# A change to a kernel

A Trainium2 kernel in raw Bass. Each change is traced through the code before it is run; then its result is given, and at the end why.

## The inputs

From the reference program:

~~~python
kernel_name = 'mk_perceiver_d2_seqx_r4_f9fba0'
~~~

The reference program's inputs, by name, type and shape:

~~~text
x: float32 [1, 256, 512]
ctx_2048: float32 [1, 4096, 512]
L0_xattn_Wq: float32 [512, 2048]
L0_xattn_Wk: float32 [512, 2048]
L0_xattn_Wv: float32 [512, 2048]
L0_xattn_Wo: float32 [2048, 512]
L0_attn_W_qkv: float32 [512, 1536]
L0_attn_W_out: float32 [512, 512]
L0_attn_b_out: float32 [512]
L0_ffn_W_up: float32 [512, 512]
L0_ffn_W_down: float32 [512, 512]
L0_ffn_W_gate: float32 [8, 512]
L0_ffn_W_expert: float32 [512, 512]
L1_xattn_W_qkv: float32 [1536, 512]
L1_xattn_W_o: float32 [512, 512]
L1_xattn_beta_q: float32 []
L1_xattn_beta_k: float32 []
L1_xattn_gate: float32 []
L1_xattn_log_tau: float32 []
L1_attn_W_qkv: float32 [512, 1536]
L1_attn_b_qkv: float32 [1536]
L1_attn_W_proj: float32 [512, 512]
L1_attn_b_proj: float32 [512]
L1_ffn_router_w: float32 [64, 512]
L1_ffn_w1: float32 [64, 192, 512]
L1_ffn_v1: float32 [64, 192, 512]
L1_ffn_w2: float32 [64, 192, 512]
~~~

## The kernel

This version passes the check below. Parts that the changes do not touch are left out, as marked.

~~~python
from contextlib import ExitStack
import numpy as np
import concourse.bass as bass
from concourse import mybir
F32 = mybir.dt.float32
F32R = mybir.dt.float32r
BF16 = mybir.dt.bfloat16
U32 = mybir.dt.uint32
ALU = mybir.AluOpType
ACT = mybir.ActivationFunctionType
AX = mybir.AxisListType
P = 128
T, D = 256, 512
TT, DT = T // P, D // P
# ... lines 15 to 19 left out
XH, XHD = 16, 128
SH, SHD = 16, 32
NE0 = 8
CLIP = 54
E, TOPK, FF, CAP = 64, 8, 192, 64
PAIRS = E // 2
HT = 2 * FF // P
# ... lines 27 to 31 left out
NH = XH * NCH
def matmuls(e, dst, terms):
    for n, (lhs, rhs) in enumerate(terms):
        last = e.matmul(dst, lhs, rhs, start=(n == 0), stop=(n == len(terms) - 1))
    return last
def three_pass(pairs):
    return [t for (lh, ll), (rh, rl) in pairs for t in ((lh, rh), (ll, rh), (lh, rl))]
class Steps:
    def __init__(self, sem):
        self.sem, self.count = sem, 0
    def done(self, instruction):
        self.count += 1
        instruction.then_inc(self.sem, 1)
    def wait(self, e):
        e.wait_ge(self.sem, self.count)
def build(nc, a, out):
    ctx = ExitStack()
    with ctx:
        def sems(names):
            return [ctx.enter_context(nc.semaphore(n)) for n in names.split()]
# ... lines 52 to 54 left out
        def place(offset, *specs):
            places[0] += 1
            with ExitStack() as scope:
                if offset:
                    sb(f"gap{places[0]}", [P, offset // 4], F32, scope)
                return [sb(n, shape, dt, scope) for n, shape, dt in specs]
        x = sb("x", [P, TT, D])
        xT = sb("xT", [P, DT, T])
        ident = sb("ident", [P, P])
        ones_col = sb("ones_col", [P, 1])
        half = sb("half", [P, TT])
        stats = sb("stats", [P, TT, 6])
        meanvar = sb("meanvar", [P, TT, 2])
        vareps = sb("vareps", [P, TT])
        rstd = sb("rstd", [P, TT])
        small = sb("small", [P, 8])
        flags = sb("flags", [P, 8], mybir.dt.int32)
        banks = [ctx.enter_context(nc.psum_tensor(f"bank{i}", [P, 512], F32)) for i in range(6)]
        twin = ctx.enter_context(nc.psum_tensor("bank67", [P, 1024], F32))
# ... lines 74 to 80 stand in the diff
            e.memset(half[:], -0.5).then_inc(consts_set, 1)
            e.wait_ge(consts_set, 1)
            e.affine_select(out=ident[:], in_=ident[:], compare_op=ALU.not_equal, fill=1.0, base=0,
                            pattern=[[-1, P]], channel_multiplier=1).then_inc(consts_set, 1)
        def norm_stats(e, n, i):
            own.done(e.bn_stats(stats[:, i, :], x[:, i, :]))
            own.wait(e)
            own.done(e.bn_aggr(meanvar[:, i, :], stats[:, i, :]))
            own.wait(e)
            e.tensor_scalar(vareps[:, i:i + 1], meanvar[:, i, 1:2], EPS, None, ALU.add).then_inc(ln_var, 1)
        def norm_apply(e, n, i, xn):
            e.wait_ge(ln_rstd, TT * n + i + 1)
            e.tensor_scalar(xn[:, i, :], x[:, i, :], meanvar[:, i, 0:1], rstd[:, i:i + 1], ALU.subtract, ALU.mult).then_inc(ln_xn, 1)
        def gpsimd_norm(e, n):
            if n == 0:
                e.wait_ge(consts_set, 3)
# ... lines 97 to 99 left out
        def stay_awake(e, bank, count):
            for _ in range(count):
                e.matmul(bank[:, 0:P], ident[:], ident[:], start=True, stop=True)
        def norm_turn(e, n, i, xn, bank):
            e.wait_ge(ln_xn, TT * n + i + 1)
            for c in range(DT):
                t = e.transpose(bank[:, c * P:(c + 1) * P], xn[:, i, c * P:(c + 1) * P], ident[:])
            t.then_inc(ln_turned, 1)
        def norm_move(e, n, i, bank):
            e.wait_ge(ln_turned, TT * n + i + 1)
            e.copy(xT[:, :, i * P:(i + 1) * P], bank.rearrange("p (c t) -> p c t", c=4)).then_inc(ln_xT, 1)
        HPQ = 4
        QW = HPQ * XHD
        QUADS = XH // HPQ
        LATE = XH - HPQ
        cT_hi, cT_lo = place(0, ("cT_hi", [P, NCH, DT, CH], F32R), ("cT_lo", [P, NCH, DT, CH], F32R))
        (S, wqo_raw, wk_raw, wk_hi, wk_lo, wv_hi, wv_lo, q_hi, q_lo, k_hi, k_lo,
         mx, mrow, mxr, oT, esum_t, v_out, v_back, esum, e_hi, e_lo) = place(
# ... lines 118 to 126 left out
        ctx_raw = place(LANDING, ("ctx_raw0", [P, DT, CH], F32))
        ctx_raw += place(WORK + 2 * KVT * T, *[(f"ctx_raw{i}", [P, DT, CH], F32) for i in (1, 2)])
        v_late, k2_hi, k2_lo, e2_hi, e2_lo = place(
            WV_PLACE, ("v_late", [P, CT, 2, XHD], F32R), ("k2_hi", [P, CH], F32R), ("k2_lo", [P, CH], F32R),
            ("e2_hi", [P, CT, T], F32R), ("e2_lo", [P, CT, T], F32R))
        ones_r, = place(WORK + 4 * (KVT * T + D), ("ones_r", [P, P], F32R))
        TAIL = NH - NCH
        v_tail0, = place(WV_PLACE + 4 * CT * 2 * XHD, ("v_tail0", [P, CT, 2, XHD], F32R))
        v_tail1, = place(WORK + 4 * (KVT * T + D + DT * P), ("v_tail1", [P, CT, 2, XHD], F32R))
# ... lines 136 to 139 left out
        x_in, wqo_in, wk_in, wv_in = sems("x_in wqo_in wk_in wv_in")
        ctx_in = sems("ctx_in0 ctx_in1 ctx_in2 ctx_in3")
        half_in, = sems("half_in")
        spilled = sems("spilled0 spilled1")
        v_in = sems("v_in0 v_in1 v_in2 v_in3")
        wk_rounded, wk_split, wv_rounded, wv_split, ctx_rounded, ctx_split = sems(
            "wk_rounded wk_split wv_rounded wv_split ctx_rounded ctx_split")
        q_projected, q_rounded, q_split, k_projected, k_rounded, k_split = sems(
            "q_projected q_rounded q_split k_projected k_rounded k_split")
        scored, s_stored, max_folded, max_ready, shifted, raised, e_rounded, e_split, e_summed = sems(
            "scored s_stored max_folded max_ready shifted raised e_rounded e_split e_summed")
        v_projected, v_rounded, v_split, weighed = sems("v_projected v_rounded v_split weighed")
        o_moved, sum_folded, sum_ready, sum_inverted, y_projected, x_added = sems(
# ... lines 153 to 175 left out
        def v_ring(n):
# ... lines 177 to 193 left out
        def sync_cross(e):
# ... lines 195 to 197 left out
            def load_ctx(j):
                b, _ = landing[j]
# ... lines 200 to 209 left out
            def load_wv(g, c=0):
                to, _, _, sem, _, count = wv_piece(g, c)
# ... lines 212 to 215 left out
                e.dma_start(to, a["wv"][g, :, c, :] if g else a["wv"][g]).then_inc(sem, 16)
            def spill(u):
                g, kt = divmod(u, KVT)
                place_of, _ = v_places(u)
                sem, _ = v_spilled(u)
                e.wait_ge(v_split, u + 1)
                for_heads = v_dram[HPQ * g:HPQ * (g + 1), kt // CT, :, kt % CT, :, :].rearrange("q p l d -> p q (l d)")
                e.dma_start(for_heads, place_of[:].bitcast(F32).rearrange("p q l d -> p q (l d)")).then_inc(sem, 16)
# ... lines 224 to 262 left out
        def tensor_cross(e):
# ... lines 264 to 272 left out
            def project_k(h, j):
# ... lines 274 to 278 left out
                elif n:
                    e.wait_ge(v_split, QUADS * KVT)
                _, _, b = k_place(n)
# ... lines 282 to 288 left out
            def scores(h, j):
                n = h * NCH + j
                hi, lo, _ = k_place(n)
# ... lines 292 to 300 left out
            def project_v(u):
                g, kt = divmod(u, KVT)
                j, kk = kt // CT, slice(kt % CT * P, (kt % CT + 1) * P)
                _, b = v_places(u)
# ... lines 305 to 313 left out
            def weigh(h, j):
                n = h * NCH + j
                v, landed_v, value = v_ring(n)
                high, low = e_place(n)
                e.wait_ge(landed_v, value)
# ... lines 319 to 349 left out
            e.wait_ge(consts_set, IDENT_SET)
# ... lines 351 to 399 left out
        def scalar_cross(e):
            def round_wk(h):
# ... lines 402 to 404 left out
                e.copy(wk_hi[:], wk_raw[:]).then_inc(wk_rounded, 1)
            def round_wv(g, c=0):
                raw, hi, _, sem, value, _ = wv_piece(g, c)
                e.wait_ge(sem, value)
                if g:
                    e.wait_ge(v_projected, KVT * g)
                e.copy(hi, raw).then_inc(wv_rounded, 1)
# ... lines 412 to 416 left out
            def round_ctx(j):
                b, value = landing[j]
                for n, cs in enumerate(CTX_HALVES if j == 0 else (slice(0, DT),)):
                    if j == 0 and n == 0:
                        e.wait_ge(half_in, 16)
                    else:
                        e.wait_ge(ctx_in[b], value)
                    e.copy(cT_hi[:, j, cs], ctx_raw[b][:, cs]).then_inc(ctx_rounded, 1)
            def round_k(h, j):
                n = h * NCH + j
                hi, _, b = k_place(n)
# ... lines 428 to 430 left out
                e.copy(hi[:], banks[b][:]).then_inc(k_rounded, 1)
            def store_scores(h, j):
# ... lines 433 to 443 left out
                e.copy(S[:, j * CT:(j + 1) * CT, :].rearrange("p a t -> p (a t)"), twin[:]).then_inc(s_stored, 1)
# ... lines 445 to 449 left out
            def round_e(h, j):
# ... lines 451 to 456 left out
                e.copy(e_place(n)[0][:], S[:, j * CT:(j + 1) * CT, :]).then_inc(e_rounded, 1)
            def round_v(u):
# ... lines 459 to 462 left out
                e.copy(place_of[:, :, 0, :].bitcast(F32R), banks[b][:].rearrange("p (q d) -> p q d", q=HPQ)).then_inc(v_rounded, 1)
            def move_o(h):
# ... lines 465 to 467 left out
                e.copy(oT[:], banks[O_BANK][:, 0:T]).then_inc(o_moved, 1)
# ... lines 469 to 548 left out
            e.copy(esum_t[:], banks[SUM_BANK][:, 0:T]).then_inc(sum_folded, 1)
        def vector_cross(e):
# ... lines 551 to 553 left out
            def split_wv(g, c=0):
                raw, hi, lo, _, _, count = wv_piece(g, c)
# ... lines 556 to 561 left out
            def split_ctx(j):
                b, _ = landing[j]
# ... lines 564 to 572 left out
            def keep_max(h, j):
# ... lines 574 to 584 left out
                if j == NCH - 1:
# ... lines 586 to 588 left out
                    e.tensor_reduce(mxr[:], mx[:].rearrange("p a t -> p t a"), AX.X, ALU.max).then_inc(max_folded, 1)
# ... lines 590 to 595 left out
            def sum_e(h, j):
# ... lines 597 to 599 left out
                if j == 0:
                    if h:
                        e.wait_ge(sum_folded, h)
                    e.tensor_tensor(esum[:], Sj[:, 0:2], Sj[:, 2:4], ALU.add).then_inc(e_summed, 1)
                else:
                    for m, two in enumerate((Sj[:, 0:2], Sj[:, 2:4])):
                        e.wait_ge(e_summed, summed(h, j - 1) + m)
                        e.tensor_tensor(esum[:], esum[:], two, ALU.add).then_inc(e_summed, 1)
# ... lines 608 to 618 left out
            def fold_sum(h):
# ... lines 620 to 622 left out
                e.tensor_reduce(esum_t[:], esum[:].rearrange("p a t -> p t a"), AX.X, ALU.add).then_inc(sum_folded, 1)
# ... lines 624 to 628 left out
            def add_tile(h, i):
                e.wait_ge(y_projected, h + 1)
                e.wait_ge(sum_inverted, h + 1)
                e.scalar_tensor_tensor(x[:, i, :], banks[Y_BANKS[i]][:], small[:, i:i + 1], x[:, i, :],
                                       ALU.mult, ALU.add).then_inc(x_added, 1)
# ... lines 634 to 755 left out
        def gpsimd_cross(e):
            def load_v(n):
                h, j = divmod(n, NCH)
                buf, sem, _ = v_ring(n)
# ... lines 760 to 811 left out
        w_gate, w_router = place(WORK + 82 * KB, ("w_gate", [P, DT, NE0], F32), ("w_router", [P, DT, E], F32))
# ... lines 813 to 881 left out
        def tensor_attention(e, k):
            w, w_out, _, _, _, xn, qkT, v, q8, k8, v8, eT, _, _, _, _ = att_mem[k]
            qs, ks, vs = (q8, k8, v8) if k == 0 else (qkT[:, 0:4, :], qkT[:, 4:8, :], v)
            base = SH * k
            def scores(f, heads):
                if heads[0]:
                    e.wait_ge(as_max, base + SHG * f + 1)
                elif f:
                    e.wait_ge(as_max, base + SHG * f)
                for n in range(TT):
                    for r in heads:
                        rows = head_rows(r)
                        t = e.matmul(row_bank(r)[:, n * T:(n + 1) * T], qs[rows, f, n * P:(n + 1) * P], ks[rows, f, :], start=True, stop=True)
                t.then_inc(as_done, 1)
            def turn_maxima(f):
                if f:
                    e.wait_ge(as_raised, base + SHG * (f - 1) + 1)
# ... lines 899 to 906 left out
            def scores_turned(f):
                e.wait_ge(as_moved, 4 * k + f + 1)
                if f:
                    e.wait_ge(as_raised, base + SHG * f)
                elif k:
                    e.wait_ge(qk_moved, 4 * (k + 1))
                for kt in range(TT):
                    for r in range(SHG):
                        rows = head_rows(r)
# ... lines 916 to 922 left out
            def weigh_group(f):
                e.wait_ge(as_raised, base + SHG * (f + 1))
# ... lines 925 to 931 left out
                if f == 2:
                    e.wait_ge(as_max, base + SH)
# ... lines 934 to 965 left out
            e.wait_ge(consts_set, ATT_SET[k])
# ... lines 967 to 978 left out
            for f in range(4):
# ... lines 980 to 983 left out
                else:
                    e.wait_ge(as_max, base + SH)
# ... lines 986 to 1004 left out
        def att_mags(k):
            xn, eT = att_mem[k][5], att_mem[k][11]
            return eT[:, RING - 2:RING, :].rearrange("p a b -> p (a b)"), xn[:].rearrange("p i d -> p (i d)")
        def scalar_attention(e, k):
            _, _, _, b_qk, _, _, qkT, v, _, _, _, eT, _, _, _, sc = att_mem[k]
# ... lines 1010 to 1027 left out
            def move_maxima(f):
# ... lines 1029 to 1031 left out
                e.copy(negsT[:, f % 2, :], turned_bank(0)[:, 0:T]).then_inc(as_moved, 1)
# ... lines 1033 to 1054 left out
            if k == 0:
                scale_to_e4m3(1)
                for i in range(TT):
                    e.wait_ge(av_projected, i + 1)
                    e.copy(v[:, i, :], v_bank(k, i)).then_inc(av_moved, 1)
# ... lines 1060 to 1064 left out
        def vector_attention(e, k):
            _, _, b_out, _, b_v, xn, qkT, v, q8, k8, v8, _, inv, mx, rest, sc = att_mem[k]
            tensors = (qkT[:, 0:4, :], qkT[:, 4:8, :], v[:])
            def largest(n):
# ... lines 1069 to 1072 left out
                e.tensor_reduce(sc[:, 10 + n:11 + n], tensors[n], AX.XY, ALU.max, apply_absolute_value=True).then_inc(mag_found, 1)
# ... lines 1074 to 1091 left out
            def maxima(f, heads):
# ... lines 1093 to 1095 left out
                for r in heads:
                    e.tensor_reduce(mx[:, f % 2, :, r], row_bank(r).rearrange("p (n t) -> p n t", n=TT), AX.X, ALU.max).then_inc(as_max, 1)
# ... lines 1098 to 1120 left out
            def add_v_bias(i):
                e.wait_ge(av_projected, TT * k + i + 1)
                e.tensor_tensor(v[:, i, :], v_bank(k, i), b_v[:], ALU.add).then_inc(av_moved, 1)
# ... lines 1124 to 1137 left out
            e.wait_ge(consts_set, ATT_SET[k])
# ... lines 1139 to 1164 left out
            for i in range(TT):
                n = TT * k + i
                e.wait_ge(att_out, n + 1)
                e.tensor_tensor(x[:, i, :], OUT_OF[i][:], x[:, i, :], ALU.add).then_inc(att_added, 1)
# ... lines 1169 to 1171 left out
        def gpsimd_quantise(e):
            sc = att_mem[0][-1]
            for n in range(3):
                e.wait_ge(mag_found, n + 1)
                e.partition_all_reduce(sc[:, n:n + 1], sc[:, 10 + n:11 + n], P, bass.bass_isa.ReduceOp.max).then_inc(mag_max, 1)
        w_up, w_down, w_exp, _, hT, xn3, g3 = place(
# ... lines 1178 to 1183 left out
        up_ready, up_moved, gate_ready, gate_best, gate_neg, gate_raised = sems(
            "up_ready up_moved gate_ready gate_best gate_neg gate_raised")
        exp_ready, exp_added, down_ready, ffn_added = sems("exp_ready exp_added down_ready ffn_added")
# ... lines 1187 to 1239 left out
        def vector_ffn(e):
# ... lines 1241 to 1253 left out
            def add_expert(i):
                e.wait_ge(exp_ready, i + 1)
                e.scalar_tensor_tensor(x[:, i, :], banks[EXP_BANKS[i]][:], g3[:, 32 * i + 16:32 * i + 17], x[:, i, :],
                                       ALU.mult, ALU.add).then_inc(exp_added, 1)
            def add_shared(i):
                e.wait_ge(down_ready, i + 1)
                e.wait_ge(exp_added, i + 1)
                e.tensor_tensor(x[:, i, :], banks[4][:], x[:, i, :], ALU.add).then_inc(ffn_added, 1)
# ... lines 1262 to 1280 left out
        coef_raised, coef_ready, q4_projected, q4_rounded, q4_split = sems(
            "coef_raised coef_ready q4_projected q4_rounded q4_split")
        m_scored, m_stored, m_kept, best_max = sems("m_scored m_stored m_kept best_max")
        over_found, over_all, threshold_set, full_done0, full_done1 = sems(
            "over_found over_all threshold_set full_done0 full_done1")
        full_done = (full_done0, full_done1)
        p_raised, p_kept, p_inverted, p_turns, p_moved = sems("p_raised p_kept p_inverted p_turns p_moved")
        m_weighed, av_ready, av_turned, av_back, m_out, mem_added = sems("m_weighed av_ready av_turned av_back m_out mem_added")
# ... lines 1289 to 1392 left out
        def scalar_memory(e):
# ... lines 1394 to 1412 left out
            def av_tile(i):
                e.wait_ge(av_turned, i + 1)
                e.copy(xT[:, :, i * P:(i + 1) * P], av_bank(i).rearrange("p (c t) -> p c t", c=DT)).then_inc(av_back, 1)
            def round_q4(i):
                tok = slice(i * P, (i + 1) * P)
                e.wait_ge(q4_projected, i + 1)
                e.copy(qT_hi[:, :, tok], twin[:].rearrange("p (f t) -> p f t", f=DT)[:, :, tok]).then_inc(q4_rounded, 1)
# ... lines 1420 to 1443 left out
        def vector_memory(e):
# ... lines 1445 to 1493 left out
            def mask_tile(i):
# ... lines 1495 to 1499 left out
                own.done(e.tensor_reduce(best(i, 14), sums4[:, i, :], AX.X, ALU.add))
                own.wait(e)
                e.reciprocal(best(i, 15), best(i, 14)).then_inc(p_inverted, 1)
            def av_tile(i):
# ... lines 1504 to 1507 left out
                e.tensor_tensor(x[:, i, :], banks[4 + i][:], x[:, i, :], ALU.add).then_inc(mem_added, 1)
# ... lines 1509 to 1518 left out
        def find_coefficient(e):
            e.wait_ge(coef_raised, 1)
            own.done(e.tensor_scalar(col4(6), col4(4), 1.0, None, ALU.add))
# ... lines 1522 to 1524 left out
            own.done(e.tensor_scalar(col4(8), col4(7), -1.0, 1.0, ALU.mult, ALU.add))
            own.wait(e)
            own.done(e.tensor_tensor(col4(9), col4(8), col4(1), ALU.mult))
            own.wait(e)
            own.done(e.scalar_tensor_tensor(col4(10), col4(7), col4(0), col4(9), ALU.mult, ALU.add))
            own.wait(e)
            own.done(e.tensor_scalar(col4(11), col4(10), float(D) ** -0.5, None, ALU.mult))
            own.wait(e)
            e.wait_ge(coef_raised, 2)
            e.tensor_tensor(col4(12), col4(11), col4(5), ALU.mult).then_inc(coef_ready, 1)
        def gpsimd_memory(e):
# ... lines 1536 to 1561 stand in the diff
        sel_made, gathered, xg_moved, gates_found, gates_moved = sems("sel_made gathered xg_moved gates_found gates_moved")
# ... lines 1563 to 1576 stand in the diff
            e.wait_ge(consts_set, LOW_ONES)
            e.affine_select(out=low[:], in_=low[:], compare_op=ALU.is_gt, fill=0.0, base=0,
                            pattern=[[1, P]], channel_multiplier=-1).then_inc(consts_set, 1)
            e.iota(slot_row_i[:], pattern=[[1, CAP]], base=1, channel_multiplier=0).then_inc(consts_set, 1)
            for n, rows in enumerate(halves):
                e.wait_ge(consts_set, MASKS_SET + n + 1)
                e.iota(slot_col_i[rows], pattern=[[0, 1]], base=1, channel_multiplier=1).then_inc(consts_set, 1)
            e.wait_ge(consts_set, SLOTS_COUNTED)
# ... lines 1585 to 1590 stand in the diff
                e.dma_start(ring[p][:], a["w_moe"][p]).then_inc(moe_in[p], 16)
# ... lines 1592 to 1597 stand in the diff
            for s, rows in enumerate(halves):
                e.dma_start(slot_all[rows, 0:FIRST], by_half[s, 0:FIRST].unsqueeze(0).to_broadcast([P // 2, FIRST, T])).then_inc(slots_in, 16)
            e.wait_ge(slots_in, 32)
            for s, rows in enumerate(halves):
                e.dma_start(slot_all[rows, FIRST:], by_half[s, FIRST:].unsqueeze(0).to_broadcast([P // 2, PAIRS - FIRST, T])).then_inc(slots_in, 16)
            for p in range(N_RING, PAIRS):
                e.wait_ge(hid_down, p - N_RING + 1)
                e.dma_start(ring[p % N_RING][:], a["w_moe"][p]).then_inc(moe_in[p % N_RING], 16)
            for i in range(TT):
                e.wait_ge(y_added, i + 1)
# ... lines 1608 to 1646 stand in the diff
            def turn(p):
# ... lines 1648 to 1654 stand in the diff
            def down(p):
                w2 = ring[p % N_RING]
                e.wait_ge(hid_moved, p + 1)
                if p >= 2:
                    e.wait_ge(y_split, p - 1)
                for s, rows in enumerate(halves):
                    e.matmul(banks[Y_BANK[p % 2]][rows], hidT[:, p % 2, rows], w2[:, W2 + s * D:W2 + (s + 1) * D], start=True, stop=False)
                e.matmul(banks[Y_BANK[p % 2]][:], hidT[:, p % 2, P:2 * P], w2[:, W2 + 2 * D:], start=False, stop=True).then_inc(hid_down, 1)
            def spread_out(p):
                e.wait_ge(y_split, p + 1)
                e.wait_ge(selT_made, p + 1)
                for i in range(TT):
                    for part in (y_hi, y_lo):
                        t = e.matmul(banks[OUT_BANKS[i]][:], selT[:, p % 2, i * P:(i + 1) * P], part[:, p % 2, :],
                                     start=(p == 0 and part is y_hi), stop=(p == PAIRS - 1 and part is y_lo))
                t.then_inc(spread, 1)
            e.wait_ge(*landed["router"])
            for i in range(TT):
                stay_awake(e, banks[5], 2 + 8 * i)
                norm_turn(e, 5, i, xn6, banks[i])
                stay_awake(e, banks[4], 2)
                e.wait_ge(ln_xT, TT * 5 + i + 1)
                matmuls(e, banks[2 + i][:, 0:E],
                        [(xT[:, c, i * P:(i + 1) * P], w_router[:, c, :]) for c in range(DT)]).then_inc(routed, 1)
            e.wait_ge(consts_set, MASKS_SET)
            stay_awake(e, banks[0], 5)
            e.wait_ge(route_masked, 1)
            e.matmul(banks[0][:, 0:E], low[:], mask[:, 0, :], start=True, stop=True)
            matmuls(e, banks[0][:, E:2 * E], [(ones_m[:], mask[:, 0, :]), (low[:], mask[:, 1, :])]).then_inc(ranked, 1)
            stay_awake(e, GATHER_B, 7)
            e.wait_ge(slot_made, 1)
            for i in range(TT):
# ... lines 1687 to 1702 stand in the diff
                    spread_out(p - 2)
# ... lines 1704 to 1714 stand in the diff
                    e.wait_ge(spread, p - 1)
                e.copy(y_hi[:, p % 2, :], banks[Y_BANK[p % 2]][:]).then_inc(y_rounded, 1)
            for i in range(TT):
                norm_move(e, 5, i, banks[i][:])
                e.wait_ge(routed, i + 1)
                e.copy(logit[:, i, :], banks[2 + i][:, 0:E]).then_inc(logits_moved, 1)
                if i == 0:
                    e.wait_ge(ln_xn, TT * 6)
                    e.copy(xn_hi[:], xn6[:]).then_inc(xn_rounded, 1)
            for i in range(TT):
# ... lines 1725 to 1731 stand in the diff
                    e.wait_ge(hid_up, p + 1)
# ... lines 1733 to 1746 stand in the diff
                    e.tensor_tensor(sel[:, g % 2, i, :].rearrange("p (n s) -> p n s", s=CAP),
                                    slot[:, i, experts].unsqueeze(2).to_broadcast([P, EPP * GROUP, CAP]),
                                    slot_row[:].unsqueeze(1).to_broadcast([P, EPP * GROUP, CAP]), ALU.is_equal).then_inc(sel_made, 1)
            def move_gates(g):
# ... lines 1751 to 1759 stand in the diff
                    e.wait_ge(consts_set, SLOTS_SET)
                if p == FIRST:
                    e.wait_ge(slots_in, 64)
                if p >= 2:
                    e.wait_ge(spread, p - 1)
                e.tensor_scalar(selT[:, p % 2, :], slot_all[:, p, :], slot_col[:], None, ALU.is_equal).then_inc(selT_made, 1)
            def make_hid(p):
# ... lines 1767 to 1773 stand in the diff
                    e.wait_ge(hid_turned, p - 1)
                e.wait_ge(hid_silu, p + 1)
                e.scalar_tensor_tensor(h[:, p % 2, 0:P], up_b[:, FF:FF + P], gs[:, g % 2, n:n + 1], sa[:, p % 2, 0:P],
                                       ALU.mult, ALU.mult).then_inc(hid_made, 1)
                for s, rows in enumerate(halves):
                    e.scalar_tensor_tensor(h[rows, p % 2, P + s * REST:P + (s + 1) * REST], up_b[rows, FF + P:2 * FF],
                                           gs[rows, g % 2, n:n + 1], sa[rows, p % 2, P:FF], ALU.mult, ALU.mult).then_inc(hid_made, 1)
            def move_hid(p):
# ... lines 1782 to 1784 left out
                e.tensor_copy(hidT[:, p % 2, :], TURN_B[:, 0:2 * P]).then_inc(hid_moved, 1)
            def split_y(p):
# ... lines 1787 to 1789 left out
                e.tensor_tensor(y_lo[:, p % 2, :], banks[Y_BANK[p % 2]][:], y_hi[:, p % 2, :].bitcast(F32), ALU.subtract).then_inc(y_split, 1)
            for i in range(TT):
                e.wait_ge(logits_moved, i + 1)
                own.done(e.max(route(i, 8, 16), logit[:, i, :]))
                if i == 0:
                    e.wait_ge(xn_rounded, 1)
                    e.tensor_tensor(xn_lo[:], xn6[:], xn_hi[:].bitcast(F32), ALU.subtract).then_inc(xn_split, 1)
            own.wait(e)
            for i in range(TT):
                own.done(e.match_replace(left[:, i, :], route(i, 8, 16), logit[:, i, :], -3.0e38))
                e.tensor_scalar(route(i, 0), route(i, 8), -1.0, None, ALU.mult).then_inc(route_best, 1)
            own.wait(e)
            e.tensor_scalar(mask[:], left[:], -1.0e38, None, ALU.is_lt).then_inc(route_masked, 1)
            e.wait_ge(ranked, 1)
            e.wait_ge(route_masked, 1)
            e.scalar_tensor_tensor(slot[:].rearrange("p i n -> p (i n)"), banks[0][:, 0:TT * E], 1.0,
                                   mask[:].rearrange("p i n -> p (i n)"), ALU.add, ALU.mult).then_inc(slot_made, 1)
            e.wait_ge(slot_made, 1)
            e.wait_ge(consts_set, SLOTS_SET)
            make_sel(0)
            e.wait_ge(slot_turned, 1)
            e.tensor_copy(slotT[:], TURN_B[0:E, 0:T]).then_inc(slot_moved, 1)
            for i in range(TT):
                e.wait_ge(route_raised, i + 1)
                own.done(e.scalar_tensor_tensor(gate_w[:, i, :], raised6[:, i, :], 1.0, mask[:, i, :], ALU.mult, ALU.mult,
                                                accum_out=route(i, 1)))
# ... lines 1816 to 1822 stand in the diff
                e.scalar_tensor_tensor(low_part, gates, route(i, 2), high.bitcast(F32), ALU.mult, ALU.subtract).then_inc(route_gate, 1)
            move_gates(0)
            make_sel(1)
            for p in range(PAIRS + 1):
# ... lines 1827 to 1839 stand in the diff
            for i in range(TT):
                e.tensor_tensor(y[:, i, :], banks[OUT_BANKS[i]][:], x[:, i, :], ALU.add).then_inc(y_added, 1)
        block = ctx.enter_context(nc.Block())
        @block.tensor
        def _(e):
            tensor_cross(e)
            tensor_attention(e, 0)
            tensor_ffn(e)
            tensor_memory(e)
            tensor_attention(e, 1)
            tensor_moe(e)
        @block.vector
        def _(e):
# ... lines 1853 to 1859 left out
        def _(e):
# ... lines 1861 to 1867 left out
        def _(e):
            gpsimd_constants(e)
            gpsimd_norm(e, 0)
            gpsimd_cross(e)
            gpsimd_norm(e, 1)
            gpsimd_attention(e, 0)
            gpsimd_quantise(e)
            gpsimd_norm(e, 2)
            gpsimd_norm(e, 3)
            gpsimd_memory(e)
            gpsimd_norm(e, 4)
# ... lines 1879 to 1884 stand in the diff
            sync_attention(e, 0)
            sync_ffn(e)
            sync_memory(e)
            sync_attention(e, 1)
            sync_moe_weights(e)
            sync_moe(e)
def width_tiles(w):
    return w.reshape(DT, P, -1).transpose(1, 0, 2)
def kernel(**inputs):
    import concourse.bacc as bacc
    from concourse.bass_utils import run_bass_kernel_spmd
    i = {k: np.asarray(v) for k, v in inputs.items()}
    ctx = i["ctx_2048"][0]
    heads = lambda w: w.reshape(DT, P, XH, XHD).transpose(2, 1, 0, 3)
    up = np.concatenate([i["L1_ffn_w1"], i["L1_ffn_v1"]], axis=1).reshape(PAIRS, 2, 2 * FF, DT, P).transpose(0, 4, 1, 3, 2)
    w2 = i["L1_ffn_w2"]
    w2_main = w2[:, :P].reshape(PAIRS, 2, P, D).transpose(0, 2, 1, 3)
    moe = (up.reshape(PAIRS, P, -1), w2_main.reshape(PAIRS, P, -1), w2[:, P:].reshape(PAIRS, P, D))
    laid = {
# ... lines 1904 to 1915 left out
        "w_moe": np.concatenate(moe, axis=2),
# ... lines 1917 to 1919 left out
    for name, v in laid.items():
        v = np.ascontiguousarray(v)
        arrays[f"in_{name}"] = v
        aps[name] = nc.dram_tensor(f"in_{name}", v.shape, mybir.dt.from_np(v.dtype), kind="ExternalInput").ap()
    y = nc.dram_tensor("y_out", (T, D), F32, kind="ExternalOutput").ap()
    build(nc, aps, y.rearrange("(i p) d -> p i d", p=P))
    got = run_bass_kernel_spmd(nc, [arrays], core_ids=[0])
    return got.results[0]["y_out"].reshape(1, T, D)
~~~

## The check

Each version is built for the chip and then run in the instruction-level simulator with its race detector on. The run must end, and the outputs must be finite and agree with the reference within bounds. A version can fail by a data race, a semaphore race, a deadlock, NaN or inf, wrong values, a read of memory that it has not written, or a refusal by the build. The simulator fills memory that was never written with NaN and refuses most reads of bytes that still belong to an earlier tile.

## Change 1, to the kernel above

~~~diff
--- before.py
+++ after.py
@@ -74,7 +74,7 @@
         consts_set, = sems("consts_set")
         ln_var, ln_rstd, ln_xn, ln_turned, ln_xT, vector_step = sems("ln_var ln_rstd ln_xn ln_turned ln_xT vector_step")
         own = Steps(vector_step)
-        IDENT_SET, ATT_SET, LOW_ONES, MASKS_SET, SLOTS_COUNTED, SLOTS_SET, H_ZEROED = 4, (8, 9), 10, 12, 15, 17, 18
+        IDENT_SET, ATT_SET, LOW_ONES, MASKS_SET, SLOTS_COUNTED, SLOTS_SET, H_ZEROED, IDS_COUNTED, IDS_SET = 4, (8, 9), 10, 12, 15, 17, 18, 19, 20
         def gpsimd_constants(e):
             e.memset(ident[:], 0.0).then_inc(consts_set, 1)
             e.memset(ones_col[:], 1.0).then_inc(consts_set, 1)
@@ -1536,26 +1536,30 @@
             for i in range(TT):
                 e.wait_ge(over_found, i + 1)
                 e.partition_all_reduce(best(i, 12), best(i, 11), P, bass.bass_isa.ReduceOp.max).then_inc(over_all, 1)
-        N_RING, EPP, GROUP, FIRST = 7, 2, 4, 4
+        N_RING, EPP, GROUP, FIRST, N_ROWS = 7, 2, 4, 4, 4
         NG = PAIRS // GROUP
         UPW = DT * 2 * FF
         W2 = EPP * UPW
         WPP = W2 + 3 * D
         REST = FF - P
         ring = place(0, *[(f"w{i}", [P, WPP], F32) for i in range(N_RING)])
-        (xn6, xn_hi, xn_lo, logit, raised6, left, mask, gate_w, gate_parts, slot, slotT, slot_all, sel, xg, sa, h, hidT, gs, y_hi, y_lo, selT, y, sc6,
-         low, ones_m, slot_row, slot_col, slot_row_i, slot_col_i) = place(
+        (xn6, xn_hi, xn_lo, logit, raised6, left, mask, gate_w, gate_parts, slot, slotT, slot_all, sel, xg, rows6, xgT, sa, h, hidT, gs, y_hi, y_lo, selT, y, sc6,
+         low, ones_m, slot_row, slot_col, slot_row_i, slot_col_i, ids_i, ids) = place(
             WORK, ("xn6", [P, TT, D], F32), ("xn_hi", [P, TT, D], F32R), ("xn_lo", [P, TT, D], F32R),
-            ("logit", [P, TT, E], F32), ("raised6", [P, TT, E], F32), ("left", [P, TT, E], F32), ("mask", [P, TT, E], F32), ("gate_w", [P, TT, E], F32), ("gate_parts", [P, TT, PAIRS, 2, EPP], F32R),
+            ("logit", [P, TT, E], F32), ("raised6", [P, TT, E], F32), ("left", [P, TT, E], F32), ("mask", [P, TT, E], F32), ("gate_w", [P, TT, E], F32), ("gate_parts", [P, TT, PAIRS, 3 * EPP], F32R),
             ("slot", [P, TT, E], F32), ("slotT", [E, T], BF16), ("slot_all", [P, PAIRS, T], BF16),
-            ("sel", [P, 2, TT, GROUP * P], F32R), ("xg", [P, 2, DT, GROUP * P], F32),
+            ("sel", [P, 2, TT, GROUP * P], F32R), ("xg", [P, DT, GROUP * P], F32),
+            ("rows6", [P, N_ROWS, D], F32), ("xgT", [P, 2, DT, P], F32),
             ("sa", [P, 2, FF], F32), ("h", [P, 2, 2 * P], F32), ("hidT", [P, 2, 2 * P], F32), ("gs", [P, 2, GROUP], F32),
             ("y_hi", [P, 2, D], F32R), ("y_lo", [P, 2, D], F32R), ("selT", [P, 2, T], F32R),
             ("y", [P, TT, D], F32), ("sc6", [P, TT, 32], F32),
             ("low", [P, P], F32), ("ones_m", [P, P], F32), ("slot_row", [P, CAP], F32), ("slot_col", [P, 1], F32),
-            ("slot_row_i", [P, CAP], mybir.dt.int32), ("slot_col_i", [P, 1], mybir.dt.int32))
+            ("slot_row_i", [P, CAP], mybir.dt.int32), ("slot_col_i", [P, 1], mybir.dt.int32),
+            ("ids_i", [P, TT, PAIRS, EPP], mybir.dt.int32), ("ids", [P, 2, GROUP], U32))
         moe_in = sems(" ".join(f"moe_in{n}" for n in range(N_RING)))
-        slots_out, slots_in, y_out = sems("slots_out slots_in y_out")
+        slots_out, slots_in, y_out, rows_turned = sems("slots_out slots_in y_out rows_turned")
+        ROWS_OUT = 16 * (2 * (QUADS - 1) + 1 + TT)
+        VALUES_IN = [max(value for _, sem, value in map(v_ring, range(NH)) if sem is v_in[n]) for n in range(N_ROWS)]
         xn_rounded, xn_split, routed, logits_moved, route_best, route_raised, route_masked = sems(
             "xn_rounded xn_split routed logits_moved route_best route_raised route_masked")
         ranked, slot_made, slot_turned, slot_moved, route_gate = sems("ranked slot_made slot_turned slot_moved route_gate")
@@ -1563,14 +1567,18 @@
         hid_up, hid_silu, hid_made, hid_turned, hid_moved, hid_down = sems("hid_up hid_silu hid_made hid_turned hid_moved hid_down")
         y_rounded, y_split, selT_made, spread, y_added = sems("y_rounded y_split selT_made spread y_added")
         slots_dram = nc.dram_tensor("slots_dram", [E, T], BF16, kind="Internal").ap()
+        xn_dram = nc.dram_tensor("xn_dram", [T, D], F32, kind="Internal").ap()
         by_half = slots_dram.rearrange("(p s) t -> s p t", s=2)
         OUT_BANKS, UP_BANKS, Y_BANK = (0, 1), (2, 3), (4, 5)
         TURN_B, GATHER_B = twin[:, 0:D], twin[:, D:2 * D]
         halves = (slice(0, P // 2), slice(P // 2, P))
         def route(i, lo, hi=None):
             return sc6[:, i, lo:(hi or lo + 1)]
-        def gather_bank(g, c):
-            return GATHER_B if g or c == 0 else banks[(3, 4, 5)[c - 1]][:]
+        def gather_bank(c):
+            return GATHER_B if c == 0 else banks[(3, 4, 5)[c - 1]][:]
+        def rows_landed(p):
+            return v_in[p % N_ROWS], VALUES_IN[p % N_ROWS] + 16 * ((p - GROUP) // N_ROWS + 1)
+        PART = 3 * EPP
         def gpsimd_slots(e):
             e.memset(low[:], 1.0).then_inc(consts_set, 1)
             e.memset(ones_m[:], 1.0).then_inc(consts_set, 1)
@@ -1585,6 +1593,19 @@
             e.tensor_copy(slot_row[:], slot_row_i[:]).then_inc(consts_set, 1)
             e.tensor_copy(slot_col[:], slot_col_i[:]).then_inc(consts_set, 1)
             e.memset(h[:], 0.0).then_inc(consts_set, 1)
+            e.iota(ids_i[:], pattern=[[P, TT], [0, PAIRS], [0, EPP]], base=0, channel_multiplier=1).then_inc(consts_set, 1)
+            e.wait_ge(consts_set, IDS_COUNTED)
+            e.tensor_copy(gate_parts[:, :, :, 2 * EPP:], ids_i[:]).then_inc(consts_set, 1)
+        def gpsimd_rows(e):
+            e.wait_ge(half_in, ROWS_OUT)
+            for p in range(GROUP, PAIRS):
+                g, n = divmod(p, GROUP)
+                if n == 0:
+                    e.wait_ge(gates_moved, 3 * (g + 1))
+                if p >= GROUP + N_ROWS:
+                    e.wait_ge(rows_turned, p - N_ROWS - GROUP + 1)
+                e.indirect_dma_start(rows6[:, p % N_ROWS, :], None, xn_dram,
+                                     bass.IndirectOffsetOnAxis(ap=ids[:, g % 2, n:n + 1], axis=0)).then_inc(v_in[p % N_ROWS], 16)
         def sync_moe_weights(e):
             e.wait_ge(m_weighed, TT)
             for p in range(N_RING):
@@ -1592,6 +1613,9 @@
             e.wait_ge(mem_added, TT)
             e.dma_start(w_router[:], a["router"]).then_inc(x_in, 16)
         def sync_moe(e):
+            for i in range(TT):
+                e.wait_ge(ln_xn, TT * 5 + i + 1)
+                e.dma_start(xn_dram[i * P:(i + 1) * P, :], xn6[:, i, :]).then_inc(half_in, 16)
             e.wait_ge(slot_moved, 1)
             e.dma_start(slots_dram, slotT[:]).then_inc(slots_out, 16)
             e.wait_ge(slots_out, 16)
@@ -1608,39 +1632,46 @@
                 e.dma_start(out[:, i, :], y[:, i, :]).then_inc(y_out, 16)
             e.wait_ge(y_out, 16 * TT)
         def tensor_moe(e):
-            def gather(g, c):
+            def gather(c):
                 if c == 0:
-                    e.wait_ge(sel_made, TT * (g + 1))
-                    if g == 0:
-                        e.wait_ge(xn_split, 1)
-                if g:
-                    e.wait_ge(xg_moved, 1 if g == 1 and c == 0 else DT * g + c)
+                    e.wait_ge(sel_made, TT)
+                    e.wait_ge(xn_split, 1)
                 cols = slice(c * P, (c + 1) * P)
-                matmuls(e, gather_bank(g, c), [(xn[:, i, cols], sel[:, g % 2, i, :]) for i in range(TT) for xn in (xn_hi, xn_lo)]).then_inc(gathered, 1)
+                matmuls(e, gather_bank(c), [(xn[:, i, cols], sel[:, 0, i, :]) for i in range(TT) for xn in (xn_hi, xn_lo)]).then_inc(gathered, 1)
             def find_gates(g):
+                e.wait_ge(sel_made, TT * (g + 1))
                 if g == 0:
                     e.wait_ge(route_gate, TT)
                     e.wait_ge(slot_moved, 1)
+                    e.wait_ge(consts_set, IDS_SET)
                 else:
-                    e.wait_ge(hid_moved, GROUP * g - 1)
+                    e.wait_ge(gates_moved, 3 * g)
+                    if g > 1:
+                        e.wait_ge(hid_moved, GROUP * (g - 1))
                 for n in range(GROUP):
                     pair = slice(n * P, (n + 1) * P)
-                    t = matmuls(e, TURN_B[:, 2 * P + 4 * n:2 * P + 4 * n + 4],
-                                [(sel[:, g % 2, i, pair], gate_parts[:, i, GROUP * g + n, :, :]) for i in range(TT)])
+                    t = matmuls(e, TURN_B[:, 2 * P + PART * n:2 * P + PART * (n + 1)],
+                                [(sel[:, g % 2, i, pair], gate_parts[:, i, GROUP * g + n, :]) for i in range(TT)])
                 t.then_inc(gates_found, 1)
+            def turn_rows(p):
+                e.wait_ge(*rows_landed(p))
+                e.wait_ge(xg_moved, DT + p - GROUP)
+                for c in range(DT):
+                    t = e.transpose(GATHER_B[:, c * P:(c + 1) * P], rows6[:, p % N_ROWS, c * P:(c + 1) * P], ident[:])
+                t.then_inc(rows_turned, 1)
             def up(p):
                 g, n = divmod(p, GROUP)
                 e.wait_ge(moe_in[p % N_RING], 16 * (p // N_RING + 1))
                 if p >= 2:
                     e.wait_ge(hid_made, 3 * (p - 1))
+                if p >= GROUP:
+                    e.wait_ge(xg_moved, DT + p - GROUP + 1)
                 for c in range(DT):
-                    if n == 0:
-                        e.wait_ge(xg_moved, DT * g + c + 1)
-                    if p == 1 and c == 0:
-                        e.wait_ge(xg_moved, DT)
+                    if p == 0:
+                        e.wait_ge(xg_moved, c + 1)
                     for s, rows in enumerate(halves):
-                        at = n * P + s * P // 2
-                        t = e.matmul(banks[UP_BANKS[p % 2]][rows, 0:2 * FF], xg[:, g % 2, c, at:at + P // 2],
+                        inputs = xg[:, c, n * P:(n + 1) * P] if g == 0 else xgT[:, p % 2, c, :]
+                        t = e.matmul(banks[UP_BANKS[p % 2]][rows, 0:2 * FF], inputs[:, s * P // 2:(s + 1) * P // 2],
                                      ring[p % N_RING][:, s * UPW + c * 2 * FF:s * UPW + (c + 1) * 2 * FF],
                                      start=(c == 0), stop=(c == DT - 1))
                 t.then_inc(hid_up, 1)
@@ -1648,7 +1679,7 @@
                 e.wait_ge(hid_made, 3 * (p + 1))
                 if p:
                     e.wait_ge(hid_moved, p)
-                e.wait_ge(gates_moved, 2 * min((p + 1) // GROUP + 1, NG))
+                e.wait_ge(gates_moved, 3 * min(p // GROUP + 2, NG))
                 for n in range(2):
                     t = e.transpose(TURN_B[:, n * P:(n + 1) * P], h[:, p % 2, n * P:(n + 1) * P], ident[:])
                 t.then_inc(hid_turned, 1)
@@ -1687,16 +1718,16 @@
                 t = e.transpose(TURN_B[0:E, i * P:(i + 1) * P], slot[:, i, :], ident[:])
             t.then_inc(slot_turned, 1)
             for c in range(DT):
-                gather(0, c)
+                gather(c)
             find_gates(0)
             for p in range(PAIRS + 2):
                 g, n = divmod(p, GROUP)
                 if p < PAIRS:
                     up(p)
-                if g + 1 < NG:
-                    gather(g + 1, n)
-                    if n == GROUP - 1:
-                        find_gates(g + 1)
+                if n == 0 and g + 1 < NG:
+                    find_gates(g + 1)
+                if GROUP <= p + 1 < PAIRS:
+                    turn_rows(p + 1)
                 if 1 <= p <= PAIRS:
                     down(p - 1)
                 if p >= 2:
@@ -1704,11 +1735,14 @@
                 if p < PAIRS:
                     turn(p)
         def scalar_moe(e):
-            def move_xg(g, c):
-                e.wait_ge(gathered, DT * g + c + 1)
-                if g >= 2:
-                    e.wait_ge(hid_up, GROUP * (g - 1))
-                e.copy(xg[:, g % 2, c, :], gather_bank(g, c)).then_inc(xg_moved, 1)
+            def move_xg(c):
+                e.wait_ge(gathered, c + 1)
+                e.copy(xg[:, c, :], gather_bank(c)).then_inc(xg_moved, 1)
+            def move_rows(p):
+                e.wait_ge(rows_turned, p - GROUP + 1)
+                if p >= GROUP + 2:
+                    e.wait_ge(hid_up, p - 1)
+                e.copy(xgT[:, p % 2].rearrange("p c s -> p (c s)"), GATHER_B).then_inc(xg_moved, 1)
             def round_y(p):
                 e.wait_ge(hid_down, p + 1)
                 if p >= 2:
@@ -1725,7 +1759,7 @@
                 e.wait_ge(route_best, i + 1)
                 e.activation(raised6[:, i, :], logit[:, i, :], ACT.Exp, bias=route(i, 0)).then_inc(route_raised, 1)
             for c in range(DT):
-                move_xg(0, c)
+                move_xg(c)
             for p in range(PAIRS + 1):
                 g, n = divmod(p, GROUP)
                 if p < PAIRS:
@@ -1733,14 +1767,15 @@
                     if p >= 2:
                         e.wait_ge(hid_made, 3 * (p - 1))
                     e.activation(sa[:, p % 2, :], banks[UP_BANKS[p % 2]][:, 0:FF], ACT.Silu).then_inc(hid_silu, 1)
-                if g + 1 < NG:
-                    move_xg(g + 1, n)
+                if GROUP <= p + 1 < PAIRS:
+                    move_rows(p + 1)
                 if p:
                     round_y(p - 1)
         def vector_moe(e):
             def make_sel(g):
+                if g == 2:
+                    e.wait_ge(gathered, DT)
                 if g >= 2:
-                    e.wait_ge(gathered, DT * (g - 1))
                     e.wait_ge(gates_found, g - 1)
                 experts = slice(EPP * GROUP * g, EPP * GROUP * (g + 1))
                 for i in range(TT):
@@ -1751,9 +1786,12 @@
                 e.wait_ge(gates_found, g + 1)
                 if g >= 2:
                     e.wait_ge(hid_made, 3 * GROUP * (g - 1))
+                if g >= 3:
+                    e.wait_ge(rows_turned, GROUP * (g - 2))
+                found = TURN_B[:, 2 * P:2 * P + PART * GROUP].rearrange("p (n k) -> p n k", k=PART)
+                e.tensor_copy(ids[:, g % 2, :], found[:, :, 2 * EPP]).then_inc(gates_moved, 1)
                 for s, rows in enumerate(halves):
-                    e.tensor_reduce(gs[rows, g % 2, :], TURN_B[rows, 2 * P + s:2 * P + 4 * GROUP:2].rearrange("p (n k) -> p n k", k=2),
-                                    AX.X, ALU.add).then_inc(gates_moved, 1)
+                    e.tensor_reduce(gs[rows, g % 2, :], found[rows, :, s:2 * EPP:EPP], AX.X, ALU.add).then_inc(gates_moved, 1)
             def make_selT(p):
                 if p == 0:
                     e.wait_ge(slots_in, 32)
@@ -1767,7 +1805,7 @@
                 g, n = divmod(p, GROUP)
                 up_b = banks[UP_BANKS[p % 2]]
                 if n == 0:
-                    e.wait_ge(gates_moved, 2 * (g + 1))
+                    e.wait_ge(gates_moved, 3 * (g + 1))
                 if p == 0:
                     e.wait_ge(consts_set, H_ZEROED)
                 if p >= 2:
@@ -1816,7 +1854,7 @@
                 own.wait(e)
                 own.done(e.reciprocal(route(i, 2), route(i, 1)))
                 own.wait(e)
-                high, low_part = gate_parts[:, i, :, 0, :], gate_parts[:, i, :, 1, :]
+                high, low_part = gate_parts[:, i, :, 0:EPP], gate_parts[:, i, :, EPP:2 * EPP]
                 gates = gate_w[:, i, :].rearrange("p (n s) -> p n s", s=EPP)
                 own.done(e.tensor_scalar(high, gates, route(i, 2), None, ALU.mult))
                 own.wait(e)
@@ -1827,13 +1865,13 @@
                 g, n = divmod(p, GROUP)
                 if p < PAIRS:
                     make_hid(p)
-                if n == GROUP - 1 and g + 1 < NG:
+                if n == 0 and g + 1 < NG:
                     move_gates(g + 1)
                 if p:
                     split_y(p - 1)
                 if p < PAIRS:
                     move_hid(p)
-                    if n == GROUP - 1 and g + 2 < NG:
+                    if n == 1 and g + 2 < NG:
                         make_sel(g + 2)
                     make_selT(p)
             e.wait_ge(spread, PAIRS)
@@ -1879,6 +1917,7 @@
             gpsimd_attention(e, 1)
             gpsimd_norm(e, 5)
             gpsimd_slots(e)
+            gpsimd_rows(e)
         @block.sync
         def _(e):
             sync_cross(e)
~~~

### Trace

**Step 1. The hunks in order.**
- Constants: `IDS_COUNTED, IDS_SET` = 19, 20 on `consts_set`.
- Layout at `WORK`: `gate_parts` goes to `3 * EPP` columns, `xg` loses its double buffer, and `rows6`, `xgT`, `ids_i`, `ids` are new.
- Semaphores: `rows_turned` is new, `half_in` and `v_in[0..3]` are reused, with constants `ROWS_OUT` and `VALUES_IN`.
- `xn_dram` is new. `gather_bank` and `gather` serve group 0 only.
- GpSimd: iota and copy of ids, then `gpsimd_rows` with indirect DMAs into `rows6`.
- Sync: `xn6` goes to `xn_dram`.
- Tensor: `find_gates` writes 6 columns per pair in `TURN_B`. `turn_rows` writes `GATHER_B`. `up` reads `xg` or `xgT`. The wait in `turn` changes.
- Scalar: `move_rows`. Vector: waits in `make_sel`, three increments in `move_gates`, slices of `gate_parts`, and the trips on which each is called.

**Step 2. Counts on `consts_set`.** `low`, `ones_m` and the affine select give 10, 11, 12. The iotas give 13, 14, 15, the two copies 16 and 17, and `h` 18. The new iota gives 19 and the copy 20. `e.wait_ge(consts_set, IDS_COUNTED)` needs every earlier increment, and the Q7 cores are thereby joined. The constants agree.

**Step 3. Are the ids right?** The iota gives `i*P + partition` over [TT, PAIRS, EPP]. `xn_dram[i * P:(i + 1) * P, :]` holds the same token order. A one-hot `sel` times an id of at most 255 is exact. Column 4 of six is the id. `s:2 * EPP:EPP` takes columns s and s+2, the high and low parts of expert s. An empty slot gives id 0, so a legal row, and its gate is 0. The values agree.

**Step 4. Bank 6 (`TURN_B`).** At p=0 `find_gates(1)` waits `gates_moved` 3, so the first read is over. At p=4 `find_gates(2)` waits `gates_moved` 6 and `hid_moved` 4, so `move_hid(3)` is done. At p=24 `find_gates(7)` waits 21 and 24. `turn(p)` waits 3*min(p//4+2, 8): 6 at p=0, 9 at p=4, 24 at p=24. Vector reaches each through `if n == 0 and g + 1 < NG: move_gates(g + 1)` before it needs `hid_turned`. No cycle and no bank conflict here.

**Step 5. `sel`.** `make_sel(2)` runs at Vector p=1. It waits `gathered` 4 and `gates_found` 1, both made before the Tensor loop. `make_sel(7)` at p=21 waits `gates_found` 6, which comes from `find_gates(5)` at p=16. Each user of the old half has finished.

**Step 6. Row ring.** Pair 4 goes to slot 0 and lands at VALUES+16. Pair 8 goes to slot 0 after `rows_turned` 1, which is `turn_rows(4)`, and lands at +32. Pair 31 goes to slot 3 after `rows_turned` 24, the count of pair 27. `ids[:, 1]` is rewritten by `move_gates(3)` after `rows_turned` 4, the count of pair 7. All consistent. One semaphore per slot satisfies the Trainium skill's DMA page on in-flight transfers.

**Step 7. `GATHER_B` and `xgT`.** `turn_rows(4)` at Tensor p=3 waits `xg_moved` 4, and `turn_rows(5)` waits 5. `move_rows(6)` waits `hid_up` 5, so `up(4)` has released `xgT[:, 0]`. `up(4)` waits `xg_moved` 5. Scalar reaches `move_rows(4)` at p=3 and needs `hid_up` 4, already issued. Ordered.

**Step 8. Reused DMA counts.** `ROWS_OUT` is 16*(6+1+2) = 144. The earlier seven uses of `half_in`, and the values in `v_ring`, lie in omitted lines, so they stay unjudged.

**Step 9. Does the enlarged layout stay clear of its neighbour?** `w_gate` and `w_router` are placed at `WORK + 82 * KB`, byte 83968 if KB is 1024. `w_gate` takes 128 bytes (4*8*4) and `w_router` takes 84096 to 85120. `w_router` is still live in the MoE stage. Running offsets from `WORK` in the new list:
- three xn buffers 12288; five of 512 make 14848; `gate_parts` 1536 makes 16384
- `slot` 16896, `slotT` 17408, `slot_all` 33792, `sel` 41984
- `xg` 50176, `rows6` 58368, `xgT` 62464
- `sa` 64000, `h` 66048, `hidT` 68096, `gs` 68128
- `y_hi` and `y_lo` 76320, `selT` 78368, `y` 82464, `sc6` 82720
- `low` 83232, `ones_m` 83744, `slot_row` 84000, `slot_col` 84004
- `slot_row_i` 84260, `slot_col_i` 84264, `ids_i` 84776, `ids` 84808

The old list had `gate_parts` 512 smaller, `xg` 8192 larger, and no `rows6`, `xgT`, `ids_i` or `ids`. Its end was 84264-512+8192-12288 = 79656, below 83968. The new list crosses the mark: `slot_row_i`, `slot_col_i`, `ids_i` and `ids` lie on `w_router`. Padding each tensor to 32 bytes moves these offsets up by a few dozen bytes and keeps the overlap.

**Step 10. Does any wait separate the two uses?** The router arrives by `e.dma_start(w_router[:], a["router"]).then_inc(x_in, 16)` after `mem_added`. Tensor reads it in `(xT[:, c, i * P:(i + 1) * P], w_router[:, c, :])` after `ln_xT` 11 and 12, and increments `routed`. GpSimd issues `e.iota(slot_row_i[:], ...)` and later `e.iota(ids_i[:], ...)` in `gpsimd_slots`, directly after `gpsimd_norm(e, 5)`. The printed waits in that function are on `consts_set` only, never on `routed` or `x_in`. The semaphore that norm 5 feeds runs towards Vector, then Tensor, so Tensor's read of the second tile comes later in the chain than GpSimd's release. Nothing orders the iotas before or after the router matmuls, nor against the router DMA, whose arrival is awaited by Tensor. The Trainium skill's overview page says engines synchronise only through semaphores.

**Step 11. What would follow in values?** Small int32 patterns read as floats are nearly zero weights, so the logits and the routing would also be wrong if the iota lands first. Both effects come from the same missing order.

**Step 12. Capacity.** The new end, `WORK`+84808, is below the end of `w_router` at `WORK`+85120, which already fits. The build has no new reason to refuse space.

**Step 13. Forecast.** Gate, ring and bank protocols hold on the printed lines. The fault met first is the overlap of `slot_row_i` and `ids_i` with the live `w_router`, written by GpSimd without any order against the router load and the Tensor reads. The race detector should report it on any schedule. Wrong routing ranks second, and a mismatch in the unseen `half_in` count third.

Verdict before the run: it fails with a data race (chance of passing: 7 in 100).

### Result

The version failed with a data race.

~~~text
RaceCondition: Single-core race (core 0)
WRITE(slot_row_i) without proper synchronization with prior op READ(w_router) which is PE instruction #7365, but this WRITE is only synchronized with PE instructions through #7356.
Prior Instruction I-8578 :  PE Matmult wait:S[ln_xT]>=11 out=[dt.float32@bank2_set:[[512, 128], [1, 64]]] in=[dt.float32@w_router_set:[[256, 128], [1, 64]], dt.float32@xT_set:[[1024, 128], [1, 128]]] start_tensor_calc=True stop_tensor_calc=False tile_size=(128, 128) tile_position=(0, 0) 
Current Instruction I-16578 :  PL Iota out=[dt.int32@slot_row_i_set:[[64, 128], [1, 64]]] pattern=[[1, 64]] base=1 channel_multiplier=0  update:S[consts_set]++1
~~~

## Trying a fix

Steps 9 and 10 found it: `slot_row_i`, at 84004 to 84260, lies on `w_router`, and GpSimd's iota is ordered only through PE #7356, before the router matmul #7365. The repair frees 4096 bytes by letting the final `y` reuse `xg`, dead after `up(3)`.

~~~diff
--- before.py
+++ after.py
@@ -1544,5 +1544,5 @@
         REST = FF - P
         ring = place(0, *[(f"w{i}", [P, WPP], F32) for i in range(N_RING)])
-        (xn6, xn_hi, xn_lo, logit, raised6, left, mask, gate_w, gate_parts, slot, slotT, slot_all, sel, xg, rows6, xgT, sa, h, hidT, gs, y_hi, y_lo, selT, y, sc6,
+        (xn6, xn_hi, xn_lo, logit, raised6, left, mask, gate_w, gate_parts, slot, slotT, slot_all, sel, xg, rows6, xgT, sa, h, hidT, gs, y_hi, y_lo, selT, sc6,
          low, ones_m, slot_row, slot_col, slot_row_i, slot_col_i, ids_i, ids) = place(
             WORK, ("xn6", [P, TT, D], F32), ("xn_hi", [P, TT, D], F32R), ("xn_lo", [P, TT, D], F32R),
@@ -1553,8 +1553,9 @@
             ("sa", [P, 2, FF], F32), ("h", [P, 2, 2 * P], F32), ("hidT", [P, 2, 2 * P], F32), ("gs", [P, 2, GROUP], F32),
             ("y_hi", [P, 2, D], F32R), ("y_lo", [P, 2, D], F32R), ("selT", [P, 2, T], F32R),
-            ("y", [P, TT, D], F32), ("sc6", [P, TT, 32], F32),
+            ("sc6", [P, TT, 32], F32),
             ("low", [P, P], F32), ("ones_m", [P, P], F32), ("slot_row", [P, CAP], F32), ("slot_col", [P, 1], F32),
             ("slot_row_i", [P, CAP], mybir.dt.int32), ("slot_col_i", [P, 1], mybir.dt.int32),
             ("ids_i", [P, TT, PAIRS, EPP], mybir.dt.int32), ("ids", [P, 2, GROUP], U32))
+        y = xg
         moe_in = sems(" ".join(f"moe_in{n}" for n in range(N_RING)))
         slots_out, slots_in, y_out, rows_turned = sems("slots_out slots_in y_out rows_turned")
~~~

The list now ends near 80712 plus padding, below 83968, so all four tensors leave `w_router`. `y[:, i, :]` has the same 512 columns in `xg`, and Vector writes it after `spread` 32, which Tensor posts after its last read of `xg`. The moved offsets could meet a tenant of an earlier stage, though GpSimd writes only after norm 5. The left-out uses of `half_in` and `v_in` remain the larger risk. Chance of passing: 81 in 100.

The patched version passed the check.

The pass confirms that freeing 4096 bytes ends the overlap; the patched version was not run on a chip. The patch cures the fault, and the row gather and its buffers all stay. It gives up only the separate `y`, and no wait is added, since Vector already waited for `spread` 32. The byte sums assume that `KB` is 1024, set in a left-out line; the pass leaves the left-out uses of `half_in` and `v_in` unproven one by one.

## Why change 1 failed

Tensors placed by offset may share bytes only where their uses of the shared bytes are ordered. That rule comes from the message and from the Trainium skill's overview page, by which engines synchronise only through semaphores; the overlap comes from the code. Before the change the list ended at 79656, below 83968, so no such order was needed. A chip would be exposed too (not run): the iota could replace router weights before they are read.

The trace in hindsight. Step 9 decided it by adding up the list, and step 10 by finding no semaphore between the two uses. Recounted, the ends 79656 and 84808, the `rows_turned` value 24 for pair 31, and the waits 21 and 24 of `find_gates(7)` all hold. Step 8 rested on left-out lines for `half_in` and `v_ring`. The failing run does not settle them, but the patched version keeps those counts and passed the check. The same pass supports steps 4 to 7 in the simulator. Step 11 names wrong values as a further effect of the overlap; the failing run stopped at the race and did not show them, and the patched version agrees with the reference.

To carry over. When a change enlarges a list placed at a fixed base, compare the byte ranges of its tensors, up to the new end, with every other list placed by offset. For each overlap, look for an order from the earlier tensor's last uses of the shared bytes, reads and writes alike, to the later one's first write of them; it may run through several engines' semaphores.
